# A change to a kernel

A Trainium2 kernel in raw Bass. Each change is traced through the code before it is run; then its result is given, and at the end why.

## The inputs

From the reference program:

~~~python
kernel_name = 'mk_lm_tower_d1_tok_ids256_r4_1c4cf9'
~~~

The reference program's inputs, by name, type and shape:

~~~text
x: int32 [8, 256]
L0_tok_byte_embed: float32 [64, 32]
L0_tok_channel_embed: float32 [4, 32]
L0_tok_start_token: float32 [32]
L0_tok_in_w: float32 [64, 32]
L0_tok_in_b: float32 [64]
L0_tok_conv_w: float32 [6, 64, 64, 3]
L0_tok_conv_b: float32 [6, 64]
L0_tok_pw_w: float32 [6, 64, 64]
L0_tok_pw_b: float32 [6, 64]
L0_tok_out1_w: float32 [64, 64]
L0_tok_out1_b: float32 [64]
L0_tok_out2_w: float32 [64, 64]
L0_tok_out2_b: float32 [64]
L0_attn_Q: float32 [8, 64, 64]
L0_attn_E: float32 [8, 64, 64]
L0_ffn_ln1_w: float32 [64]
L0_ffn_ln2_w: float32 [64]
L0_ffn_wq: float32 [64, 64]
L0_ffn_wk: float32 [32, 64]
L0_ffn_wv: float32 [32, 64]
L0_ffn_wo: float32 [64, 64]
L0_ffn_router_w: float32 [8, 64]
L0_ffn_w1: float32 [8, 170, 64]
L0_ffn_w2: float32 [8, 64, 170]
L0_ffn_w3: float32 [8, 170, 64]
~~~

## The kernel

This version passes the check below. Parts that the changes do not touch are left out, as marked.

~~~python
import concourse.bass as bass
from concourse import mybir
from contextlib import ExitStack
import numpy as np
B, T, C, V, EMB = 8, 256, 64, 64, 32
LAYERS, TAPS, PAD = 6, 3, 64
HEADS = 8
NH, NKV, HD = 4, 2, 16
NE, HID, MAIN = 8, 170, 128
REM = HID - MAIN
PAIRS, TILES, P = 4, 16, 128
RC = 3
# ... lines 13 to 19 left out
def tower(nc, x, tcn_w, tcn_b, out2_b, emb, in_b, attn_q, attn_e, qkv_w, wo_t, ln1, ln2, router,
# ... lines 21 to 24 left out
    AX = mybir.AxisListType.X
    NBLK = 3 * LAYERS + LAYERS + 2
    ctx = ExitStack()
    with ctx:
# ... lines 29 to 32 left out
        banks = ctx.enter_context(nc.psum_tensor("bank", [P, 8, 512], f32))
        bank = [banks[:, i, :] for i in range(8)]
        NQ = NBLK - 2
        NW, NX = NQ * C + 2 * P, 4 * (PAD + T)
        early = sb("early", [P, TILES * 6 * P // 2])
        Wq = early[:, 0:NQ * C].rearrange("p (n o) -> p n o", o=C)
        Wb = early[:, NQ * C:NW].rearrange("p (n o) -> p n o", o=P)
# ... lines 40 to 50 left out
        ids = idx[0:B, 0, :]
        embp = sb("embp", [EMB + 1, 2 * V + 2])
        embc = sb("embc", [EMB + 1, 2, V])
        inw2 = sb("inw2", [EMB + 1, 2, C])
        startc = sb("startc", [EMB + 1, 1])
        table = sb("table", [P, P])
        identf = sb("identf", [P, P])
# ... lines 58 to 74 left out
        ew = sb("ew", [P, 4, C])
# ... lines 76 to 88 left out
        ewx = sb("ewx", [P, 2, 4, C], f16)
        xf = sb("xf", [P, TILES, C])
        hx = sb("hx", [P, TILES, C])
# ... lines 92 to 94 left out
        NWO = NH * C + NH
# ... lines 96 to 103 left out
        selb = qst_row[0:B, 0:4 * P].rearrange("p (a c) -> p a c", c=P)
        idsb = qst_row[0:B, 4 * P:4 * P + T]
# ... lines 106 to 124 left out
        w2h = sb("w2h", [P, 2, NE, C], f16)
        w2xh = sb("w2xh", [P, 2, NE, C], f16)
        w2in = hTs[:, :, :].rearrange("p a b -> p (a b)").bitcast(f32)
        w2s = w2in[:, 0:NE * C].rearrange("p (e c) -> p e c", c=C)
        w2x = w2in[:, NE * C:2 * NE * C].rearrange("p (e c) -> p e c", c=C)
        x2 = idx[:, :, :].rearrange("p a b -> p (a b)").bitcast(f32).rearrange("p (g c) -> p g c", c=C)
# ... lines 131 to 137 left out
        moe = qst[:, :, :, :, :, :].rearrange("p a b c d e -> p (a b c d e)")[:, 0:4 * 2 * NE * C].bitcast(f32) \
            .rearrange("p (k t e c) -> p k t e c", k=NE // 2, t=4, e=2)
        fin = L
        names = ["ld_tok", "ld_emb", "ld_tcn0", "ld_tcn1", "ld_lns", "ld_attn", "ld_ffn", "ld_w1", "ld_w3", "ld_w2", "stored", "wlow_ready", "high_cast", "lns_ready",
# ... lines 142 to 148 left out
                 "parts2_ready", "v_ready", "split_ready", "stk_ps", "stk_ready", "p1_ps", "max_ready", "nms_ready",
                 "nmT_ps", "nmT_ready", "p2_ps", "exp2_ready", "y_ps", "yT_ready", "wo_ps", "x2_ready", "ym_ready",
                 "ss_ready", "r2_ready", "fs_ready", "fsplit_ready", "trf_ps", "fTs_ready", "rt_ps", "rexp_in",
                 "rexp_ready", "gate_ready", "a_ps", "b_ps", "sil_ready", "hh_ready", "w2_ps", "mix_ready",
                 "sum_ps", "added", "fin_ready", "wts_ready", "w1cast", "w2_scaled", "w2_cast", "hx_ready", "hi_ready", "lo_ready",
# ... lines 154 to 163 stand in the diff
        lP = bank[7][:, 256:288].rearrange("p (a e) -> p a e", a=4)
        sumP, recP = bank[7][:, 288:292], bank[7][:, 292:296]
        def stack_bank(g):
# ... lines 167 to 169 left out
        def _(sp):
# ... lines 171 to 173 left out
            tw = tcn_w.rearrange("c (n o) -> c n o", o=C)
# ... lines 175 to 205 left out
            for half in range(2):
# ... lines 207 to 209 left out
                tt = cos_t.rearrange("(a p) c -> p a c", a=2)
                sp.dma_start(cos4[:, 2 * half:2 * half + 2, :], tt).then_inc(S["ld_ffn"], 16)
                tt = sin_t.rearrange("(a p) c -> p a c", a=2)
                sp.dma_start(sin4[:, 2 * half:2 * half + 2, :], tt).then_inc(S["ld_ffn"], 16)
            sp.wait_ge(S["bd_zero"], 2)
            for n_ in range(NH):
                sp.dma_start(wo_sb[32 * n_:32 * n_ + HD, C * n_:C * n_ + C],
                             wo_t[HD * n_:HD * n_ + HD, :]).then_inc(S["ld_ffn"], 16)
            ov = out.rearrange("(hf p) (tt q) c -> q p hf tt c", hf=2, tt=2)
            for i in range(2 * PAIRS):
                sp.wait_ge(S["fin_ready"], i + 1)
# ... lines 221 to 223 left out
        def _(pool):
            n = [0]
            def link(ins):
                n[0] += 1
                ins.then_inc(S["gchain"], 1)
                pool.wait_ge(S["gchain"], n[0])
# ... lines 230 to 253 left out
            nc.gpsimd.affine_select(out=wo_sb[:, NH * C:NWO], in_=wo_sb[:, NH * C:NWO],
# ... lines 255 to 257 left out
            link(nc.gpsimd.memset(identf[:, :], 0.0))
            link(nc.gpsimd.affine_select(out=identf[:, :], in_=identf[:, :], compare_op=ALU.not_equal, fill=1.0,
                                         base=0, pattern=[[-1, P]], channel_multiplier=1))
            const(nc.gpsimd.tensor_copy(ident16[:, :], identf[:, :]))
            const(nc.gpsimd.tensor_copy(identb[:, :], identf[:, :]))
# ... lines 263 to 322 left out
            def head_sum(b):
                pool.wait_ge(S["ym_ready"], 2 * b + 2)
                m = ym[:, b % 2, :, :, :]
                link(nc.gpsimd.tensor_tensor(m[:, :, 0:2, :], m[:, :, 0:2, :], m[:, :, 2:4, :], ALU.add))
                link(nc.gpsimd.tensor_tensor(m[:, :, 0, :], m[:, :, 0, :], m[:, :, 1, :], ALU.add))
                nc.gpsimd.tensor_tensor(x2[:, 2 * b:2 * b + 2, :], m[:, :, 0, :], xf[:, 2 * b:2 * b + 2, :],
                                        ALU.add).then_inc(S["x2_ready"], 1)
                pool.wait_ge(S["x2_ready"], b + 1)
            def both_rows(p):
                g4 = slice(4 * p, 4 * p + 4)
                nc.gpsimd.tensor_tensor(hx[:, g4, :], h[:, g4, :], x2[:, g4, :], ALU.add).then_inc(S["hx_ready"], 1)
                pool.wait_ge(S["hx_ready"], p + 1)
            def low_part(u):
                n_, i = u // CH, u % CH
                pool.wait_ge(S["hi_ready"], u + 1)
                if n_:
                    pool.wait_ge(S["w2_ps"], 16 * (n_ - 1) + 4 * FREED[i] + 4)
                nc.gpsimd.tensor_tensor(hhx[:, i, 1, :], hh[:, u % RING, :], hhx[:, i, 0, :],
                                        ALU.subtract).then_inc(S["lo_ready"], 1)
                pool.wait_ge(S["lo_ready"], u + 1)
# ... lines 343 to 349 stand in the diff
                d_ = qst[:, p % 2, :, :, :, :]
                q_, k_ = slice(0, 4), slice(4, 6)
                link(nc.gpsimd.tensor_copy(d_[:, :, :, 0, :], r6))
                link(nc.gpsimd.tensor_tensor(t6, r6, d_[:, :, :, 0, :], ALU.subtract))
                link(nc.gpsimd.tensor_copy(d_[:, :, q_, 3, :], t6[:, :, q_, :]))
                link(nc.gpsimd.tensor_copy(d_[:, :, k_, 1, :], t6[:, :, k_, :]))
                link(nc.gpsimd.tensor_tensor(d_[:, :, q_, 5, :], t6[:, :, q_, :], d_[:, :, q_, 3, :], ALU.subtract))
                link(nc.gpsimd.tensor_tensor(d_[:, :, k_, 2, :], t6[:, :, k_, :], d_[:, :, k_, 1, :], ALU.subtract))
                for i, (heads, dst, src) in enumerate(((q_, 1, 0), (q_, 2, 0), (q_, 4, 3), (k_, 3, 0), (k_, 5, 0),
# ... lines 359 to 365 stand in the diff
                                        ALU.subtract).then_inc(S["o_low"], 1)
                pool.wait_ge(S["o_low"], g + 1)
            for g in range(TILES):
# ... lines 369 to 387 left out
            pair_parts(2)
            for b in range(1, B):
# ... lines 390 to 395 stand in the diff
                    third_root(RMS_SQUARE[b])
                head_sum(b - 1)
                if b % 2 == 0:
# ... lines 399 to 415 stand in the diff
            def conv_gelu(l, s):
                act.wait_ge(S["conv_ps"], 2 * l + s + 1)
# ... lines 418 to 537 left out
            def stacked(g):
                act.wait_ge(S["stk_ps"], g + 1)
                nc.scalar.copy(qkT[:, g, :, :].rearrange("p a b -> p (a b)"),
                               bank[stack_bank(g)][0:96, 0:384].bitcast(bf16)).then_inc(S["stk_ready"], 1)
# ... lines 542 to 551 left out
            for g in range(TILES):
# ... lines 553 to 574 left out
                if p == PAIRS - 1:
                    stacked(s)
# ... lines 577 to 593 left out
            def router_exp(p):
                act.wait_ge(S["rexp_in"], p + 1)
# ... lines 596 to 598 left out
            for b in range(B - 1):
# ... lines 600 to 602 left out
                    h_rows(3)
                if (b, 0) in STACK_B:
                    stacked(STACK_B[b, 0])
# ... lines 606 to 611 stand in the diff
                if (b, 2) in STACK_B:
                    stacked(STACK_B[b, 2])
            probs(B - 1, 0)
            y_rows(B - 2)
            probs(B - 1, 1)
            probs(B - 1, 2)
            router_exp(0)
            router_exp(1)
            def high_part(u):
                n_, i = u // CH, u % CH
                act.wait_ge(S["hh_ready"], u + 1)
                if n_:
                    act.wait_ge(S["w2_ps"], 16 * (n_ - 1) + 4 * FREED[i] + 4)
                nc.scalar.copy(hhx[:, i, 0, :], hh[:, u % RING, :]).then_inc(S["hi_ready"], 1)
# ... lines 626 to 636 stand in the diff
                if u >= 2:
                    act.wait_ge(S["hh_ready"], u - 1)
                nc.scalar.activation(sil[:, u % 2, :], bank[A_BANK[u % 2]][:, :], ACT.Silu,
# ... lines 640 to 644 left out
        def _(dve):
            n = [0]
            def link(ins):
                n[0] += 1
                ins.then_inc(S["vchain"], 1)
                dve.wait_ge(S["vchain"], n[0])
# ... lines 651 to 658 left out
            link(V_.tensor_scalar(embc[0:EMB, :, :], embp[0:EMB, 0:V].unsqueeze(1).to_broadcast([EMB, 2, V]),
                                  embp[0:EMB, 2 * V:2 * V + 1], None, ALU.add))
            link(V_.tensor_copy(inw2[:, :, :], embp[:, V:2 * V].unsqueeze(1).to_broadcast([EMB + 1, 2, C])))
            V_.tensor_tensor(startc[0:EMB, :], embp[0:EMB, 2 * V + 1:2 * V + 2], embp[0:EMB, 2 * V:2 * V + 1],
                             ALU.add).then_inc(S["embc_ready"], 1)
# ... lines 664 to 673 left out
            def residual(l, s):
# ... lines 675 to 677 left out
                V_.tensor_tensor(x_, x_, hid2[:, 2 * s:2 * s + 2, :], ALU.add).then_inc(S["x_ready"], 1)
            def last_residual(p):
# ... lines 680 to 682 left out
                V_.tensor_tensor(Xp[:, p, PAD:PAD + T], Xp[:, p, PAD:PAD + T], hid2[:, p, :], ALU.add) \
                    .then_inc(S["x_ready"], 1)
            def split16(hi, lo, src, scale, scratch):
                link(V_.tensor_scalar(scratch, src, scale, None, ALU.mult))
                link(V_.tensor_copy(hi, scratch))
                link(V_.tensor_tensor(lo, scratch, hi, ALU.subtract))
            def low(hi_, lo_, src, scale):
                return V_.scalar_tensor_tensor(lo_, src, scale, hi_, ALU.mult, ALU.subtract)
# ... lines 691 to 728 left out
            def logits_out(p):
                g4 = slice(4 * p, 4 * p + 4)
                dve.wait_ge(S["logits_ps"], p + 1)
                (V_.tensor_tensor(L[:, g4, :].rearrange("p (hf tt) v -> p tt hf v", hf=2),
                                      bank[4 + p][:, 0:256].rearrange("p (tt hf v) -> p tt hf v", tt=2, hf=2),
                                      b2bc[:, :].unsqueeze(1).unsqueeze(1).to_broadcast([P, 2, 2, V]), ALU.add)
                 .then_inc(S["logits_read"], 1))
            def ln0_a(p):
                g4 = slice(4 * p, 4 * p + 4)
                dve.wait_ge(S["logits_read"], p + 1)
                link(V_.tensor_reduce(stat[:, 2, g4], L[:, g4, :], AX, ALU.max))
# ... lines 740 to 742 left out
            def centre(p, src, c_, q_, at, ready):
                g4 = slice(4 * p, 4 * p + 4)
                link(V_.tensor_reduce(stat[:, 2, g4], src, AX, ALU.add))
                link(V_.scalar_tensor_tensor(c_, bc4(stat[:, 2, g4]), -1.0 / V, src, ALU.mult, ALU.add))
                link(V_.tensor_tensor(q_, c_, c_, ALU.mult))
                link(V_.tensor_reduce(stat[:, 9, g4], q_, AX, ALU.add))
                V_.tensor_scalar(stat[:, at, g4], stat[:, 9, g4], 1.0 / V, 1e-5, ALU.mult, ALU.add) \
# ... lines 750 to 752 left out
            def exp_sum(p):
                dve.wait_ge(S["exp_ready"], p + 1)
                V_.tensor_reduce(stat[:, 0, 4 * p:4 * p + 4], ex[:, p % 2, :, :], AX, ALU.add) \
                    .then_inc(S["lsum_ready"], 1)
            def ln0_c(p):
# ... lines 758 to 763 left out
                V_.tensor_tensor(s2[:, p % 2, :, :, :], cen[:, p % 2, :, :].unsqueeze(2).to_broadcast([P, 4, 2, V]),
                                 stat[:, 4, g4].unsqueeze(2).unsqueeze(2).to_broadcast([P, 4, 2, V]), ALU.mult) \
                    .then_inc(S["s_ready"], 1)
            def mask_omega(g):
# ... lines 768 to 770 left out
                V_.tensor_tensor(om[:, g % 2, :].rearrange("p (a t) -> p a t", t=64),
                                 bank[4][:, :].rearrange("p (a t) -> p a t", t=64),
                                 trimul[:, :].unsqueeze(1).to_broadcast([P, 8, 64]), ALU.mult) \
                    .then_inc(S["om_ready"], 1)
            def ln2_a(p):
# ... lines 776 to 778 left out
                V_.tensor_tensor(h[:, g4, :], h[:, g4, :], bank[7][:, 0:256].rearrange("p (a c) -> p a c", a=4),
                                 ALU.add).then_inc(S["h2_ready"], 1)
# ... lines 781 to 800 left out
            def rotary(p):
                dve.wait_ge(S["qkv_ps"], p + 1)
                if p == 3:
                    dve.wait_ge(S["parts2_ready"], 6)
# ... lines 805 to 815 left out
                V_.tensor_tensor(rope[:, :, :], qk, rot[:, :, :], ALU.add).then_inc(S["v_ready"], 1)
                dve.wait_ge(S["v_ready"], p + 1)
            def exact_parts(p):
                if p >= 2:
                    dve.wait_ge(S["stk_ps"], 4 * (p - 1))
                r6 = rope[:, :, :].rearrange("p a (n e) -> p a n e", e=HD)
                t6 = rot[:, :, :].rearrange("p a (n e) -> p a n e", e=HD)
                d_ = qst[:, p % 2, :, :, :, :]
                link(V_.tensor_copy(d_[:, :, :, 0, :], r6))
                link(V_.tensor_tensor(t6, r6, d_[:, :, :, 0, :], ALU.subtract))
                link(V_.tensor_copy(d_[:, :, 0:4, 3, :], t6[:, :, 0:4, :]))
                link(V_.tensor_copy(d_[:, :, 4:6, 1, :], t6[:, :, 4:6, :]))
            def exact_parts_end(p):
                t6 = rot[:, :, :].rearrange("p a (n e) -> p a n e", e=HD)
                d_ = qst[:, p % 2, :, :, :, :]
                V_.tensor_tensor(d_[:, :, 0:4, 5, :], t6[:, :, 0:4, :], d_[:, :, 0:4, 3, :], ALU.subtract)
                V_.tensor_tensor(d_[:, :, 4:6, 2, :], t6[:, :, 4:6, :], d_[:, :, 4:6, 1, :], ALU.subtract)
                V_.tensor_copy(d_[:, :, 0:4, 1, :], d_[:, :, 0:4, 0, :])
                V_.tensor_copy(d_[:, :, 0:4, 2, :], d_[:, :, 0:4, 0, :])
                V_.tensor_copy(d_[:, :, 0:4, 4, :], d_[:, :, 0:4, 3, :])
                V_.tensor_copy(d_[:, :, 4:6, 3, :], d_[:, :, 4:6, 0, :])
                V_.tensor_copy(d_[:, :, 4:6, 5, :], d_[:, :, 4:6, 0, :])
                V_.tensor_copy(d_[:, :, 4:6, 4, :], d_[:, :, 4:6, 1, :]).then_inc(S["split_ready"], 1)
                dve.wait_ge(S["split_ready"], min(p, 2) + 1)
# ... lines 840 to 861 left out
            for g in range(TILES):
# ... lines 863 to 885 left out
                if s == 3:
# ... lines 887 to 890 left out
                    if p == 2:
                        exact_parts(0)
                        exact_parts_end(0)
            def row_max(b):
                for u in range(3):
                    dve.wait_ge(S["p1_ps"], 3 * b + u + 1)
                    g, h0, nh = (2 * b, 0, 4) if u == 0 else (2 * b + 1, 2 * (u - 1), 2)
                    V_.tensor_reduce(nmx[:, g, h0:h0 + nh],
                                     bank[3 + (3 * b + u) % 2][:, :].rearrange("p (n s) -> p n s", n=nh),
                                     AX, ALU.max, negate=True).then_inc(S["max_ready"], 1)
# ... lines 901 to 915 left out
            def share(g):
# ... lines 917 to 920 left out
                link(V_.reciprocal(rec[:, g, :], bank[2][:, NH * C:NWO]))
                V_.tensor_tensor(ym[:, b % 2, g % 2, :, :], bank[2][:, 0:NH * C].rearrange("p (n c) -> p n c", n=NH),
                                 rec[:, g, :].unsqueeze(2).to_broadcast([P, NH, C]), ALU.mult) \
                    .then_inc(S["ym_ready"], 1)
            def rms_square(p):
                g4 = slice(4 * p, 4 * p + 4)
                dve.wait_ge(S["x2_ready"], 2 * p + 2)
                link(V_.tensor_tensor(sqr[:, p % 2, :, :], x2[:, g4, :], x2[:, g4, :], ALU.mult))
                link(V_.tensor_reduce(stat[:, 10, g4], sqr[:, p % 2, :, :], AX, ALU.add))
                V_.tensor_scalar(stat[:, 7, g4], stat[:, 10, g4], 1.0 / C, 1e-6, ALU.mult, ALU.add) \
                    .then_inc(S["ss_ready"], 1)
            def rms_rows(p):
# ... lines 933 to 936 left out
                V_.tensor_tensor(s2[:, p % 2, :, 0, :], x2[:, g4, :], bc4(stat[:, 8, g4]), ALU.mult) \
# ... lines 938 to 944 left out
            def router_in(p):
# ... lines 946 to 950 left out
                link(V_.tensor_reduce(stat[:, 10, g4], ps, AX, ALU.max))
                V_.tensor_tensor(l_, ps, b8(stat[:, 10, g4]), ALU.subtract).then_inc(S["rexp_in"], 1)
            def ranks(p):
                dve.wait_ge(S["rexp_ready"], p + 1)
                if p == 0:
                    dve.wait_ge(S["yT_ready"], B)
# ... lines 957 to 962 left out
                link(V_.tensor_tensor(geP, geP, low, ALU.mult))
            def ranks_end(p):
                g4 = slice(4 * p, 4 * p + 4)
                link(V_.tensor_tensor(geP, geP, gt[:, :, :, :], ALU.max))
                link(V_.tensor_reduce(gate[:, g4, :], geP, AX, ALU.add))
            def gates(p):
                g4 = slice(4 * p, 4 * p + 4)
                link(V_.scalar_tensor_tensor(gate[:, g4, :], gate[:, g4, :], 1.5, lP, ALU.is_lt, ALU.mult))
                link(V_.tensor_reduce(sumP, lP, AX, ALU.add))
                link(V_.tensor_reduce(stat[:, 9, g4], gate[:, g4, :], AX, ALU.add))
                link(V_.scalar_tensor_tensor(stat[:, 9, g4], sumP, 1e-9, stat[:, 9, g4], ALU.mult, ALU.add))
                link(V_.reciprocal(recP, stat[:, 9, g4]))
                V_.scalar_tensor_tensor(gate[:, g4, :], gate[:, g4, :], 1.0 / (HH_SCALE * FFN_SCALE),
                                        b8(recP), ALU.mult, ALU.mult) \
                    .then_inc(S["gate_ready"], 1)
                dve.wait_ge(S["gate_ready"], p + 1)
# ... lines 979 to 995 stand in the diff
                    router_rows(1, 1)
                    router_in(1)
                if b >= 1:
                    share(2 * b - 2)
                if b + 1 < B:
                    max_out(b + 1)
                if b == 6:
                    router_in(0)
                if b == 1:
# ... lines 1005 to 1012 stand in the diff
                    share(2 * b - 1)
                if b == 2:
# ... lines 1015 to 1020 left out
            def weights_of(n_, k, tt):
                return gate[:, 4 * n_ + tt.start:4 * n_ + tt.stop, 2 * k:2 * k + 2].unsqueeze(3) \
                    .to_broadcast([P, tt.stop - tt.start, 2, C])
# ... lines 1024 to 1029 stand in the diff
            def mix_add(n_, k):
                tt, b_ = slice(0, 4), DOWN_BANK[1]
                dve.wait_ge(S["w2_ps"], 16 * n_ + 4 * k + 4)
                link(V_.tensor_tensor(downs(b_, tt), downs(b_, tt), weights_of(n_, k, tt), ALU.mult))
# ... lines 1034 to 1061 stand in the diff
            for u in range(PAIRS * CH):
                n_, i = u // CH, u % CH
                dve.wait_ge(S["sil_ready"], u + 1)
# ... lines 1065 to 1067 left out
                V_.scalar_tensor_tensor(hh[:, u % RING, :], bank[B_BANK[u % 2]][:, :], HH_SCALE / FFN_SCALE,
                                        sil[:, u % 2, :], ALU.mult, ALU.mult).then_inc(S["hh_ready"], 1)
                if u in (1, 2):
                    share(TILES - 3 + u)
# ... lines 1072 to 1096 stand in the diff
                        ranks(p_)
                    if u == second:
                        ranks_end(p_)
                    if u == third:
                        gates(p_)
            mix(PAIRS - 1, 2, DOWN_BANK[0])
            mix(PAIRS - 1, 3, DOWN_BANK[1], slice(0, 2))
# ... lines 1104 to 1107 left out
        def _(pe):
            def mm(out_, l_, r_, a, z, skip=False):
                return nc.tensor.matmul(out_, l_, r_, start=a, stop=z, skip_group_check=skip)
            pads = Xp[:, :, 0:PAD].bitcast(bf16)
            def keep_busy(n_, b_):
                for _i in range(n_):
                    mm(bank[b_][:, :].rearrange("p (a t) -> p a t", a=4), pads[:, 0, :], pads, True, True)
# ... lines 1115 to 1118 left out
            for p in range(PAIRS):
                mm(bank[6 + p // 2][:, T * (p % 2) + 1:T * (p % 2) + T], selb[:, p, :], idsb[:, 1:T], True, True) \
                    .then_inc(S["ids_ps"], 1)
            pe.wait_ge(S["embc_ready"], 1)
            mm(bank[4][:, 0:64], embc[:, :, :].rearrange("p a b -> p (a b)"), embp[:, V:2 * V], True, True)
            mm(bank[4][:, 64:65], inw2[:, :, :].rearrange("p a b -> p (a b)"), startc[:, :], True, True) \
# ... lines 1125 to 1127 left out
            for p in range(PAIRS):
                pe.wait_ge(S["onehot_ready"], p + 1)
                mm(bank[p][:, 1:T], table[:, :], onehot[:, p, 1:T], True, True).then_inc(S["emb_ps"], 1)
            lo_, hi_ = slice(0, 64), slice(64, P)
            def conv(l, s):
# ... lines 1133 to 1137 left out
                for k in range(TAPS):
                    at = PAD - (TAPS - 1 - k) * 2 ** l
                    w, a, z = (TAPS + 1) * l + k, k == 0, k == TAPS - 1
                    for rows_, b_ in ((lo_, 2 * s), (hi_, 2 * s + 1)):
                        for cols_, t_ in ((lo_, 2 * s), (hi_, 2 * s + 1)):
                            r = mm(bank[b_][cols_, 0:T], Wq[rows_, w, :], Xp[rows_, t_, at:at + T], a, z, True)
                r.then_inc(S["conv_ps"], 1)
            def pointwise(l, s):
# ... lines 1146 to 1148 left out
                for rows_, b_ in ((lo_, 4 + 2 * s), (hi_, 5 + 2 * s)):
                    for cols_, t_ in ((lo_, 2 * s), (hi_, 2 * s + 1)):
                        r = mm(bank[b_][cols_, 0:T], Wq[rows_, (TAPS + 1) * l + TAPS, :], hid1[rows_, t_, :], True, True, True)
                r.then_inc(S["pw_ps"], 1)
            def out1(p):
# ... lines 1154 to 1157 left out
                mm(bank[p][:, 0:T], Wb[:, 0, :], Xp[:, p, PAD:PAD + T], True, True) \
                    .then_inc(S["out1_ps"], 1)
            def logits(p):
                pe.wait_ge(S["out_gelu"], p + 1)
                for tt in range(2):
                    r = mm(bank[4 + p][:, P * tt:P * tt + P], hid1[:, p, P * tt:P * tt + P], Wb[:, 1, :],
# ... lines 1164 to 1187 left out
            def prep(p):
# ... lines 1189 to 1195 left out
                for a in range(4):
                    r = nc.tensor.transpose(bank[0][:, P * a:P * a + P],
                                            s2[:, p % 2, a, :, :].rearrange("p a b -> p (a b)"), identf[:, :])
# ... lines 1199 to 1204 left out
            def outer_sums(p):
                pe.wait_ge(S["sTs_ready"], p + 1)
                pe.wait_ge(S["twice_ready"], p + 1)
                for hf in range(2):
                    for k in range(3):
# ... lines 1210 to 1212 left out
                        for i, (a, rows, x_, w_) in enumerate(prods):
                            r = mm(o, shl[0:rows, p % 2, a, 2 * x_:2 * x_ + 2, :].rearrange("p a b -> p (a b)"),
                                   shl[0:rows, p % 2, a, 1 + w_, :], i == 0, i == len(prods) - 1)
                r.then_inc(S["M_ps"], 1)
            def query(p, a):
# ... lines 1218 to 1224 left out
                for w in range(2):
                    r = mm(bank[2 + a % 2][:, :], qwh[:, w, a, :], rhs, w == 0, w == 1)
                r.then_inc(S["q_ps"], 1)
            def omega(g):
# ... lines 1229 to 1235 left out
                for cc in range(2):
                    t0 = P * (g % 4) + 64 * cc
                    r = mm(bank[4][:, 256 * cc:256 * cc + 256].rearrange("p (a t) -> p a t", a=4),
                           bdT[:, 2 * g + cc, :], qT[:, p % 2, :, t0:t0 + 64], True, True)
                r.then_inc(S["om_ps"], 1)
            def attend(g):
# ... lines 1242 to 1249 left out
                for cc in range(2):
# ... lines 1251 to 1253 left out
                    r = mm(o, bdS[:, 2 * g + cc, :], om[:, g % 2, 256 * cc:256 * cc + 256], True, k == 0)
                    if k:
                        r = mm(o.rearrange("p (a t) -> p a t", a=4), bdM[:, g // 2, k - 1, :],
                               qT[:, p % 2, :, t0:t0 + 64], False, True)
                r.then_inc(S["o_ps"], 1)
            def project(g):
# ... lines 1260 to 1264 left out
                for a in range(4):
                    for n, (x_, w_) in enumerate(((0, 0), (0, 1), (1, 0))):
                        r = mm(bank[7][:, 64 * (g % 4):64 * (g % 4) + 64], oTx[:, g % 2, x_, a, :], ewx[:, w_, a, :],
                               a == 0 and n == 0, a == 3 and n == 2)
                r.then_inc(S["e_ps"], 1)
            def rows(p):
# ... lines 1271 to 1274 left out
                before = (("logits_read", 2), ("v_ready", 1), ("q_ready", TILES), ("nmT_ready", 4))[p]
# ... lines 1276 to 1281 left out
            def qkv(p):
                pe.wait_ge(S["hTs_ready"], p + 1)
                if p == 0:
                    pe.wait_ge(S["wts_ready"], 2)
                for a in range(4):
                    for w in range(2):
                        r = mm(bank[QKV_BANK[p]][:, P * a:P * a + P], hTs[:, 4 * p + a, :], qkvh[:, w, :],
                               w == 0, w == 1)
# ... lines 1290 to 1299 stand in the diff
                    pe.wait_ge(S["stk_ready"], g - 1 if g < 4 else g)
                for n_ in range(6):
                    r = nc.tensor.transpose(bank[stack_bank(g)][0:96, 64 * n_:64 * n_ + 64].bitcast(bf16),
                                            qst[:, p % 2, g % 4, n_, :, :].rearrange("p a b -> p (a b)"),
                                            identb[:, :])
                r.then_inc(S["stk_ps"], 1)
            def scores_for_max(b, u):
                pe.wait_ge(S["stk_ready"], 2 * b + (1 if u == 0 else 2))
                U = 3 * b + u
                if U == 0:
                    pe.wait_ge(S["consts"], 14)
                    pe.wait_ge(S["q_ready"], TILES)
                if U == 1:
                    pe.wait_ge(S["om_ready"], TILES)
                if U >= 2:
                    pe.wait_ge(S["max_ready"], U - 1)
                o = bank[3 + U % 2]
                if u == 0:
                    mm(o[:, :], identb[:, :], mask_t[:, :, :].rearrange("p a b -> p (a b)"), True, False)
                    for n_ in range(NH):
                        r = mm(o[:, P * n_:P * n_ + P], qkT[:, 2 * b, n_, :], qkT[:, 2 * b, NH + n_ // 2, :],
                               False, n_ == NH - 1)
                else:
                    for i in range(2):
                        n_ = 2 * (u - 1) + i
                        mm(o[:, T * i:T * i + T].rearrange("p (a s) -> p a s", a=2),
                           qkT[:, 2 * b + 1, n_, :], qkT[:, 2 * b:2 * b + 2, NH + n_ // 2, :], True, False)
                        r = mm(o[:, T * i + P:T * i + T], identb[:, :], mask_t[:, 0, :], False, True)
                r.then_inc(S["p1_ps"], 1)
            def max_rows(b):
                pe.wait_ge(S["nms_ready"], b + 1)
                if b:
                    pe.wait_ge(S["nmT_ready"], b)
                if b == 0:
                    pe.wait_ge(S["stk_ready"], 3)
                if b == 4:
                    pe.wait_ge(S["v_ready"], PAIRS)
                for a in range(2):
                    r = nc.tensor.transpose(bank[0][:, 64 * a:64 * a + 64].bitcast(bf16), nms[:, b % 2, a, :],
                                            identb[:, :])
                r.then_inc(S["nmT_ps"], 1)
            def scores_shifted(b, u):
                pe.wait_ge(S["nmT_ready"], b + 1)
                U = 3 * b + u
                if U == 0:
                    pe.wait_ge(S["v_ready"], 2)
                if U == 1:
                    pe.wait_ge(S["o_ready"], TILES)
                if U >= 2:
                    pe.wait_ge(S["exp2_ready"], U - 1)
                o = bank[5 + U % 2]
                if u < 2:
                    for i in range(2):
                        n_ = 2 * u + i
                        ov_ = o[:, T * i:T * i + T].rearrange("p (a s) -> p a s", a=2)
                        mm(ov_, qkT[:, 2 * b, NH + n_ // 2, :], qkT[:, 2 * b:2 * b + 2, n_, :], True, False)
                        mm(ov_, selh[:, n_, :], nmT[:, b % 2, :, :], False, False)
                        r = mm(o[:, T * i:T * i + P], identb[:, :], mask_s[:, 0, :], False, True)
                else:
                    mm(o[:, :], identb[:, :], mask_s[:, :, :].rearrange("p a b -> p (a b)"), True, False)
                    for n_ in range(NH):
                        ov_ = o[:, P * n_:P * n_ + P]
                        mm(ov_, selh[:, n_, :], nmT[:, b % 2, 1, :], False, False)
                        r = mm(ov_, qkT[:, 2 * b + 1, NH + n_ // 2, :], qkT[:, 2 * b + 1, n_, :],
                               False, n_ == NH - 1)
                r.then_inc(S["p2_ps"], 1)
            def values(b):
                pe.wait_ge(S["exp2_ready"], 3 * b + 3)
                pe.wait_ge(S["v_ready"], b // 2 + 1)
                if b == 0:
                    pe.wait_ge(S["h2_ready"], PAIRS)
                else:
                    pe.wait_ge(S["yT_ready"], b)
                for n_ in range(NH):
                    o = bank[7][32 * n_:32 * n_ + 32, 0:T]
                    c0 = T * (n_ % 2)
                    mm(o, vaug[:, 2 * b, n_ // 2, :], pT[:, b % 2, n_ // 2, c0:c0 + T], True, False)
                    r = mm(bank[7][32 * n_:32 * n_ + 32, P:T], vaug[:, 2 * b + 1, n_ // 2, :],
                           pT[:, b % 2, 2, P * n_:P * n_ + P], False, True)
                r.then_inc(S["y_ps"], 1)
            def out_rows(b, a):
# ... lines 1381 to 1384 left out
                else:
                    pe.wait_ge(S["v_ready"], 3)
                    pe.wait_ge(S["ld_ffn"], 12 * 16)
                mm(bank[2][:, 0:NWO], yT[:, b % 2, P * a:P * a + P], wo_sb[:, :], True, True) \
                    .then_inc(S["wo_ps"], 1)
            def f_transposed(p, b_):
# ... lines 1391 to 1393 left out
                elif p == 1:
                    pe.wait_ge(S["rexp_in"], 1)
                elif p == 2:
# ... lines 1397 to 1402 stand in the diff
                r.then_inc(S["trf_ps"], 1)
            def routed(p, b_):
                pe.wait_ge(S["fTs_ready"], p + 1)
                c_ = ROUTE_BANK[p][1]
                for a in range(4):
                    for w in range(2):
                        r = mm(bank[b_][:, c_ + NE * a:c_ + NE * a + NE], fTs[:, 4 * p + a, :], rwh[:, w, :], w == 0,
# ... lines 1410 to 1423 left out
            for g in range(TILES):
# ... lines 1425 to 1445 left out
                if s == 1 and p >= 2:
                    qkv(p - 2)
                if p == PAIRS - 1:
# ... lines 1449 to 1468 stand in the diff
                stack_at(b, 0)
                if b == 3:
                    qkv(3)
                if b == 6:
                    f_transposed(0, 1)
                scores_shifted(b, 0)
                if b >= 1:
                    out_rows(b - 1, 0)
                scores_shifted(b, 1)
                if b == 6:
                    routed(0, 1)
                max_rows(b + 1)
                stack_at(b, 1)
                scores_shifted(b, 2)
# ... lines 1483 to 1485 left out
            scores_shifted(B - 1, 0)
            f_transposed(1, 1)
            values(B - 2)
            scores_shifted(B - 1, 1)
            scores_shifted(B - 1, 2)
            out_rows(B - 2, 0)
            routed(1, 1)
            def down(n_, k, t_):
# ... lines 1494 to 1497 left out
                if v >= 2:
                    pe.wait_ge(S["added" if k % 2 else "mix_ready"], v // 2)
                if v == 0:
                    pe.wait_ge(S["exp2_ready"], 3 * B)
                if v == 1:
                    pe.wait_ge(S["rexp_in"], 2)
                c = slice(P * t_, P * t_ + P)
                b_ = bank[DOWN_BANK[k % 2]]
# ... lines 1506 to 1509 left out
                for j, es in groups.items():
                    o = b_[:, P * t_ + C * (es[0] % 2):P * t_ + C * (es[-1] % 2) + C]
                    for n, (x_, w_) in enumerate(parts):
                        mm(o, hhx[:, PLACE[NE + j], x_, c],
                           w2xh[:, w_, es[0]:es[-1] + 1, :].rearrange("p e c -> p (e c)"), n == 0, False)
                    for e in es:
                        o = b_[:, P * t_ + C * (e % 2):P * t_ + C * (e % 2) + C]
                        for n, (x_, w_) in enumerate(parts):
                            r = mm(o, hhx[:, PLACE[e], x_, c], w2h[:, w_, e, :], False, e == es[-1] and n == 2)
                r.then_inc(S["w2_ps"], 1)
            def last_high():
                pe.wait_ge(S["hi_ready"], PAIRS * CH)
                pe.wait_ge(S["added"], 2 * PAIRS - 1)
                pe.wait_ge(S["gate_ready"], PAIRS)
                for t_ in range(4):
                    c, o = slice(P * t_, P * t_ + P), bank[(DOWN_BANK[1], 7)[t_ // 2]][:, P * t_:P * t_ + P]
                    for w_ in range(2):
                        mm(o, hhx[:, PLACE[NE + 2], 0, c], w2xh[:, w_, NE - 2:NE, :].rearrange("p e c -> p (e c)"),
                           t_ % 2 == 0 and w_ == 0, False)
                        for e in range(2):
                            mm(o[:, C * e:C * e + C], hhx[:, PLACE[NE - 2 + e], 0, c], w2h[:, w_, NE - 2 + e, :], False,
                               False)
            def last_low(t_):
                pe.wait_ge(S["lo_ready"], PAIRS * CH)
                c, o = slice(P * t_, P * t_ + P), bank[(DOWN_BANK[1], 7)[t_ // 2]][:, P * t_:P * t_ + P]
                mm(o, hhx[:, PLACE[NE + 2], 1, c], w2xh[:, 0, NE - 2:NE, :].rearrange("p e c -> p (e c)"), False, False)
                for e in range(2):
# ... lines 1537 to 1542 stand in the diff
                    pe.wait_ge(S["added"], 2 * PAIRS - 1)
                    pe.wait_ge(S["fin_ready"], 2 * PAIRS - 2)
                    pe.wait_ge(S["sil_ready"], PAIRS * CH)
                else:
                    pe.wait_ge(S["mix_ready"], 2 * PAIRS + (0 if k == 2 else i + 1))
                for e in range(2):
                    r = mm(bank[(SUM_BANK, A_BANK[0])[i]][:, 0:2 * C].rearrange("p (t c) -> p t c", c=C), identf[:, :],
                           moe[:, k, tt, e, :], k == 0 and e == 0, k == 3 and e == 1)
                if k == 3:
                    r.then_inc(S["sum_ps"], 1)
            for u in range(PAIRS * CH):
# ... lines 1554 to 1557 left out
                for w_, banks_, read, done in ((w1h, A_BANK, "sil_ready", "a_ps"), (w3h, B_BANK, "hh_ready", "b_ps")):
                    if u == 0:
                        pe.wait_ge(S["wlow_ready"], 2)
                        pe.wait_ge(S["nmT_ready" if w_ is w1h else "max_ready"], B if w_ is w1h else 3 * B)
                    if u == 1 and w_ is w3h:
                        pe.wait_ge(S["exp2_ready"], 3 * B - 1)
                    if u >= 2:
                        pe.wait_ge(S[read], u - 1)
                    for w in range(2):
                        r = mm(bank[banks_[u % 2]][:, :], w_[:, w, ORDER[i], :], rhs, w == 0, w == 1)
                    r.then_inc(S[done], 1)
                if u == 0:
                    out_rows(B - 2, 1)
                    values(B - 1)
                if u == 1:
# ... lines 1573 to 1585 stand in the diff
                    down(n_ - 1, 2, 3)
# ... lines 1587 to 1592 stand in the diff
                if i == 5:
                    down(n_, 0, 0)
                    down(n_, 0, 1)
# ... lines 1596 to 1601 stand in the diff
                if i == 9:
                    down(n_, 1, 2)
                    down(n_, 1, 3)
# ... lines 1605 to 1617 left out
def kernel(**inputs):
# ... lines 1619 to 1628 left out
    tcn_w = cat(layers.reshape(C, -1), t["tok_out1_w"].T, t["tok_out2_w"].T)
# ... lines 1630 to 1639 left out
    arrs = {
        "x": a["x"], "tcn_w": tcn_w, "tcn_b": tcn_b, "out2_b": t["tok_out2_b"][None, :], "emb": emb,
        "in_b": t["tok_in_b"][None, :],
        "attn_q": t["attn_Q"].transpose(1, 0, 2).reshape(C, HEADS * C),
# ... lines 1644 to 1658 left out
    args.append(nc.dram_tensor("out_0_dram", (B, T, C), _mybir.dt.float32, kind="ExternalOutput").ap())
# ... lines 1660 to 1662 left out
~~~

## The check

Each version is built for the chip and then run in the instruction-level simulator with its race detector on. The run must end, and the outputs must be finite and agree with the reference within bounds. A version can fail by a data race, a semaphore race, a deadlock, NaN or inf, wrong values, a read of memory that it has not written, or a refusal by the build. The simulator fills memory that was never written with NaN and refuses most reads of bytes that still belong to an earlier tile. The race detector takes semaphore waits and drains, with what follows from them, as order. Queue order serves between TensorE's matmuls and transposes, except in the row-tile case below; on another engine it does not order a compute instruction's write after an earlier compute instruction's read, whatever the distance. It also counts as data races, when nothing orders them, two engines on one PSUM bank and 32-partition quadrant, reads included; two matmuls from different row tiles of one tiling mode into one bank and quadrant; and two Pool instructions in which different Q7 cores both read or both write the same 16 partitions, the cores being counted from each operand's start partition. A wait on an engine's compute instruction covers its earlier compute instructions. Most reads of SBUF or PSUM bytes last written under another tensor's name are refused, padding included.

## Change 1, to the kernel above

~~~diff
--- before.py
+++ after.py
@@ -154,10 +154,10 @@
                  "wt_zero_low", "wt_zero_high"]
         S = {n: sem(n) for n in names}
         QKV_BANK = (5, 5, 2, 0)
-        STACK_B = {(0, 1): 4, (0, 2): 5, (1, 0): 6, (1, 1): 7, (2, 1): 8, (2, 2): 9, (3, 0): 10, (3, 1): 11, (4, 1): 12, (4, 2): 13,
+        STACK_B = {(1, 0): 6, (1, 1): 7, (2, 1): 8, (2, 2): 9, (3, 0): 10, (3, 1): 11, (4, 1): 12, (4, 2): 13,
                    (5, 0): 14, (5, 1): 15}
         RMS_SQUARE, RMS_ROWS = {4: 0, 5: 1, 7: 2}, {5: 0, 6: 1, 8: 2}
-        GATE_STEPS = ((4, 5, 6), (13, 14, 16), (21, 22, 24), (25, 26, 27))
+        GATE_STEPS = ((3, 4, 6), (14, 15, 16), (25, 26, 27), (30, 31, 34))
         ROUTE_BANK = ((1, 0), (1, 0), (2, 256), (2, 288))
         A_BANK, B_BANK, DOWN_BANK, SUM_BANK = (0, 4), (3, 5), (6, 1), 2
         geP = bank[7][:, 0:256].rearrange("p (a i j) -> p a i j", a=4, j=NE)
@@ -343,7 +343,7 @@
             variance_root(0)
             variance_root(1)
             def pair_parts(p):
-                pool.wait_ge(S["v_ready"], 3)
+                pool.wait_ge(S["v_ready"], p + 1)
                 pool.wait_ge(S["stk_ps"], 4 * (p - 1))
                 r6 = rope[:, :, :].rearrange("p a (n e) -> p a n e", e=HD)
                 t6 = rot[:, :, :].rearrange("p a (n e) -> p a n e", e=HD)
@@ -359,7 +359,7 @@
                                                        (k_, 4, 1))):
                     nc.gpsimd.tensor_copy(d_[:, :, heads, dst, :], d_[:, :, heads, src, :]) \
                         .then_inc(S["parts2_ready"], 1)
-                    pool.wait_ge(S["parts2_ready"], i + 1)
+                    pool.wait_ge(S["parts2_ready"], 6 * (p - 2) + i + 1)
             def low_rows(g):
                 pool.wait_ge(S["o_high"], g + 1)
                 nc.gpsimd.tensor_tensor(oTx[:, g % 2, 1, :, :], oT[:, g % 2, :, :], oTx[:, g % 2, 0, :, :],
@@ -390,6 +390,8 @@
                 if b == 1:
                     variance2_root(3)
                     square2_root(3)
+                if b == 3:
+                    pair_parts(3)
                 if b in RMS_ROWS:
                     third_split(RMS_ROWS[b])
                 if b in RMS_SQUARE and b < B - 1:
@@ -399,17 +401,17 @@
                     both_rows(b // 2 - 1)
             for u in range(PAIRS * CH):
                 low_part(u)
-                if u == 2:
+                if u == 4:
                     third_root(2)
-                if u == 3:
+                if u == 7:
                     third_split(2)
-                if u == 4:
+                if u == 10:
                     head_sum(B - 1)
-                if u == 6:
+                if u == 13:
                     third_root(3)
-                if u == 8:
+                if u == 16:
                     third_split(3)
-                if u == 12:
+                if u == 24:
                     both_rows(3)
         @block.scalar
         def _(act):
@@ -606,6 +608,9 @@
                 if b == 6:
                     f_rows(0, 1)
                 for u in range(3):
+                    if u == 2 and b == 0:
+                        stacked(4)
+                        stacked(5)
                     if u == 2 and (b, 1) in STACK_B:
                         stacked(STACK_B[b, 1])
                     probs(b, u)
@@ -626,11 +631,11 @@
             for u in range(PAIRS * CH):
                 if u == 1:
                     y_rows(B - 1)
-                if u == 7:
+                if u == 11:
                     f_rows(2, SUM_BANK)
-                if u == 13:
+                if u == 21:
                     f_rows(3, SUM_BANK)
-                if u == 20:
+                if u == 24:
                     router_exp(2)
                     router_exp(3)
                 act.wait_ge(S["a_ps"], u + 1)
@@ -979,17 +984,15 @@
             row_max(0)
             exact_parts(1)
             max_out(0)
+            exact_parts_end(1)
             for b in range(B):
                 if b + 1 < B:
                     row_max(b + 1)
                 if b == 0:
-                    exact_parts_end(1)
                     rotary(2)
                     ln2_a(3)
                 if b == 3:
                     rotary(3)
-                if b == 4:
-                    exact_parts_end(3)
                 if b in RMS_ROWS:
                     rms_rows(RMS_ROWS[b])
                 if b == 7:
@@ -1005,8 +1008,6 @@
                     ln2_b(3)
                 if b == 2:
                     ln2_c(3)
-                if b == 3:
-                    exact_parts(3)
                 if b in RMS_SQUARE:
                     rms_square(RMS_SQUARE[b])
                 if b >= 1:
@@ -1024,6 +1025,8 @@
             def downs(b_, tt):
                 return bank[b_][:, :].rearrange("p (t e c) -> p t e c", t=4, e=2)[:, tt, :, :]
             def mix(n_, k, b_, tt=slice(0, 4)):
+                if n_:
+                    dve.wait_ge(S["sum_ps"], 2 * (n_ - 1) + k // 2 + 1)
                 dve.wait_ge(S["w2_ps"], 16 * n_ + 4 * k + tt.stop)
                 V_.tensor_tensor(moe[:, k, tt, :, :], downs(b_, tt), weights_of(n_, k, tt), ALU.mult) \
                     .then_inc(S["mix_ready"], 1)
@@ -1034,28 +1037,15 @@
                 dve.wait_ge(S["mix_ready"], 2 * n_ + k // 2 + 1)
                 V_.tensor_tensor(moe[:, k - 1, :, :, :], downs(b_, tt), moe[:, k - 1, :, :, :], ALU.add) \
                     .then_inc(S["added"], 1)
-            def weigh_add(n_):
-                tt = slice(0, 4)
-                dve.wait_ge(S["w2_ps"], 16 * n_ + 16)
-                link(V_.tensor_tensor(downs(DOWN_BANK[1], tt), downs(DOWN_BANK[1], tt), weights_of(n_, 3, tt), ALU.mult))
-                dve.wait_ge(S["mix_ready"], 2 * n_ + 2)
-                link(V_.tensor_tensor(downs(DOWN_BANK[1], tt), downs(DOWN_BANK[1], tt), moe[:, 2, :, :, :], ALU.add))
-            def add_first(n_):
-                dve.wait_ge(S["added"], 2 * n_ + 1)
-                link(V_.tensor_tensor(downs(DOWN_BANK[1], slice(0, 4)), downs(DOWN_BANK[1], slice(0, 4)), moe[:, 0, :, :, :], ALU.add))
-            def add_halves(n_):
-                V_.tensor_reduce(bank[SUM_BANK][:, 0:256].rearrange("p (t c) -> p t c", c=C),
-                                 bank[DOWN_BANK[1]][:, :].rearrange("p (t e c) -> p t c e", t=4, e=2), AX, ALU.add) \
-                    .then_inc(S["added"], 1)
             def result(n_):
                 g4 = slice(4 * n_, 4 * n_ + 4)
                 dve.wait_ge(S["hx_ready"], PAIRS)
-                dve.wait_ge(S["added"], 2 * n_ + 2)
+                dve.wait_ge(S["sum_ps"], 2 * n_ + 2)
                 V_.tensor_tensor(fin[:, g4, :], bank[SUM_BANK][:, 0:256].rearrange("p (t c) -> p t c", c=C),
                                  hx[:, g4, :], ALU.add).then_inc(S["fin_ready"], 2)
             def last_result(i):
                 g2 = slice(TILES - 4 + 2 * i, TILES - 2 + 2 * i)
-                dve.wait_ge(S["sum_ps"], 1 + i)
+                dve.wait_ge(S["sum_ps"], 2 * PAIRS - 1 + i)
                 V_.tensor_tensor(fin[:, g2, :], bank[(SUM_BANK, A_BANK[0])[i]][:, 0:128]
                                  .rearrange("p (t c) -> p t c", c=C), hx[:, g2, :], ALU.add) \
                     .then_inc(S["fin_ready"], 1)
@@ -1072,25 +1062,21 @@
                 if n_ and i == 1:
                     mix(n_ - 1, 2, DOWN_BANK[0])
                 if n_ and i == 4:
-                    weigh_add(n_ - 1)
-                if n_ and i == 5:
-                    add_first(n_ - 1)
-                if n_ and i == 6:
-                    add_halves(n_ - 1)
+                    mix_add(n_ - 1, 3)
                 if n_ and i == 8:
                     result(n_ - 1)
                 if i == 7:
                     mix(n_, 0, DOWN_BANK[0])
                 if i == 10:
                     mix_add(n_, 1)
-                if u == 4:
+                if u == 7:
                     rms_rows(2)
-                if u == 8:
+                if u == 12:
                     router_in(2)
                     rms_square(3)
-                if u == 10:
+                if u == 16:
                     rms_rows(3)
-                if u == 14:
+                if u == 22:
                     router_in(3)
                 for p_, (first, second, third) in enumerate(GATE_STEPS):
                     if u == first:
@@ -1290,10 +1276,10 @@
                 r.then_inc(S["qkv_ps"], 1)
             def stack(g):
                 p = g // 4
-                if p == 2:
-                    pe.wait_ge(S["parts2_ready"], 6)
+                if p >= 2:
+                    pe.wait_ge(S["parts2_ready"], 6 * (p - 1))
                 else:
-                    pe.wait_ge(S["split_ready"], min(p, 2) + 1)
+                    pe.wait_ge(S["split_ready"], p + 1)
                 if g < 2:
                     pe.wait_ge(S[("bdT_ready", "M_ready")[g]], PAIRS)
                 else:
@@ -1397,6 +1383,7 @@
                     pe.wait_ge(S["ym_ready"], TILES)
                 else:
                     pe.wait_ge(S["rexp_in"], 3)
+                    pe.wait_ge(S["fin_ready"], 2)
                 for a in range(4):
                     r = nc.tensor.transpose(bank[b_][:, 64 * a:64 * a + 64].bitcast(f16),
                                             shl[:, p % 2, a, 1:3, :].rearrange("p a b -> p (a b)"), ident16[:, :])
@@ -1449,20 +1436,27 @@
                     stack(s)
             scores_for_max(0, 0)
             scores_for_max(0, 1)
+            scores_for_max(0, 2)
             project(TILES - 1)
-            scores_for_max(0, 2)
             rows(2)
-            qkv(2)
             def stack_at(b, place):
                 if (b, place) in STACK_B:
                     stack(STACK_B[b, place])
-            for b in range(B - 1):
+            scores_for_max(1, 0)
+            qkv(2)
+            max_rows(0)
+            scores_for_max(1, 1)
+            scores_shifted(0, 0)
+            scores_shifted(0, 1)
+            stack(4)
+            scores_for_max(1, 2)
+            stack(5)
+            scores_shifted(0, 2)
+            max_rows(1)
+            for b in range(1, B - 1):
                 scores_for_max(b + 1, 0)
-                if b == 0:
-                    max_rows(0)
                 scores_for_max(b + 1, 1)
-                if b >= 1:
-                    values(b - 1)
+                values(b - 1)
                 if b == 3:
                     rows(3)
                 scores_for_max(b + 1, 2)
@@ -1537,6 +1531,17 @@
                     r = mm(o[:, C * e:C * e + C], hhx[:, PLACE[NE - 2 + e], 1, c], w2h[:, 0, NE - 2 + e, :], False,
                            t_ % 2 == 1 and e == 1)
                 r.then_inc(S["w2_ps"], 1)
+            def sum_up(n_, k):
+                if n_ < 2 and k == 0:
+                    pe.wait_ge(S["rexp_in"], 3 + n_)
+                if n_ and k == 0:
+                    pe.wait_ge(S["fin_ready"], 2 * n_)
+                pe.wait_ge(S["added"], 2 * n_ + k // 2 + 1)
+                for e in range(2):
+                    r = mm(bank[SUM_BANK][:, 0:4 * C].rearrange("p (t c) -> p t c", c=C), identf[:, :],
+                           moe[:, k, :, e, :],
+                           k == 0 and e == 0, k == 2 and e == 1)
+                r.then_inc(S["sum_ps"], 1)
             def last_sum(k, i):
                 tt = slice(2 * i, 2 * i + 2)
                 if k == 0:
@@ -1573,13 +1578,13 @@
                     out_rows(B - 1, 0)
                 if u == 2:
                     out_rows(B - 1, 1)
-                if u == 6:
+                if u == 10:
                     f_transposed(2, SUM_BANK)
-                if u == 8:
+                if u == 12:
                     routed(2, SUM_BANK)
-                if u == 12:
+                if u == 20:
                     f_transposed(3, SUM_BANK)
-                if u == 14:
+                if u == 22:
                     routed(3, SUM_BANK)
                 if n_ and i == 0:
                     down(n_ - 1, 2, 2)
@@ -1587,6 +1592,7 @@
                 if n_ and i == 2:
                     down(n_ - 1, 3, 0)
                     down(n_ - 1, 3, 1)
+                    sum_up(n_ - 1, 0)
                 if n_ and i == 3:
                     down(n_ - 1, 3, 2)
                     down(n_ - 1, 3, 3)
@@ -1596,6 +1602,8 @@
                 if i == 6:
                     down(n_, 0, 2)
                     down(n_, 0, 3)
+                    if n_:
+                        sum_up(n_ - 1, 2)
                 if i == 8:
                     down(n_, 1, 0)
                     down(n_, 1, 1)
~~~

### Trace

1. The hunks in order.
- STACK_B loses (0,1) and (0,2); GATE_STEPS becomes (3,4,6), (14,15,16), (25,26,27), (30,31,34).
- Pool `pair_parts` waits `v_ready` p+1 and `parts2_ready` 6(p-2)+i+1. A call `pair_parts(3)` is added at b=3.
- Pool u-steps: third_root(2) 2→4, third_split(2) 3→7, head_sum(B-1) 4→10, third_root(3) 6→13, third_split(3) 8→16, `both_rows(3)` 12→24.
- ACT: `stacked(4)` and `stacked(5)` before probs(0,2); f_rows(2) 7→11, f_rows(3) 13→21, router_exp(2) and (3) 20→24.
- DVE prologue: exact_parts_end(1) moves before the b loop; exact_parts(3) and its end go.
- DVE `mix` gains a `sum_ps` wait; weigh_add, add_first and add_halves go; `result` waits `sum_ps`; `last_result` waits 2*PAIRS-1+i.
- DVE u-steps: `mix_add(n_-1, 3)` at i=4; rms_rows(2) at 7, router_in(2) and rms_square(3) at 12, rms_rows(3) at 16, router_in(3) at 22.
- PE: `stack` waits; a `fin_ready` 2 wait in f_transposed for p=3; a re-ordered b=0 section; new `sum_up` into bank 2; routing at u=10, 12, 20, 22.

2. Prologue and stacking. Does PE's new b=0 order block? `scores_for_max(1, 0)` has U=3 and waits `max_ready` 2 and `stk_ready` 3; pair 0 is stacked in the last pair's loop. `scores_shifted(0, 0)` waits `nmT_ready` 1 and `v_ready` 2. DVE's max_out(0) comes before its b loop, and rotary(2) needs qkv_ps 3 from `qkv(2)`, issued earlier on PE. `stack(4)` waits `split_ready` 2, now supplied before the b loop. `stack(5)` needs `stk_ready` 5, supplied by `stacked(4)` after probs(0,1), whose scores PE has already issued. `scores_shifted(0, 2)` comes later on PE and probs(0,2) later on ACT. No cycle appears here.

3. `pair_parts(3)`. Pool at b=3 waits `v_ready` 4, from DVE rotary(3) at b=3. That needs qkv_ps 4, from PE `qkv(3)` at b=3, after `stack_at(3, 0)`, that is stack(10). stack(10) needs `parts2_ready` 6, already given by `pair_parts(2)`. Pool also waits `stk_ps` 8, given by stack(7) at b=1. stack(12) at b=4 waits `parts2_ready` 12, from `pair_parts(3)`. The counts 7..12 match 6*(3-2)+i+1. The stacked data of pair 1 in qst[1] has been read before the overwrite. This closes.

4. Size of CH. The printed groups have one remainder chunk for three experts: REM is 42, RC is 3, and the last, `PLACE[NE + 2]`, covers `NE - 2:NE`. So there are 8 main chunks and 3 remainder chunks, CH = 11, and PAIRS*CH = 44. The definition is left out, but `i == 10` is used and GATE_STEPS ends at 34, which agree with 11.

5. Gates. gates(0) at u=6 comes before mix(0,0) at u=7. gates(1) at 16 comes before mix(1,0) at u=18. gates(2) at 27 comes before mix(2,0) at 29; gates(3) at 34 before 40. router_exp(2) and (3) at ACT u=24 need `rexp_in` 4 from DVE u=22, and ranks(2) at u=25 needs the exp from u=24. These close.

6. Bank 2 accumulation. `sum_up(n, 0)` starts at u=13, 24, 35 and `sum_up(n, 2)` ends at u=17, 28, 39. Does another starting matmul in bank 2 clear its bits between? f_transposed and routed fall at 10, 12, 20, 22, all outside those intervals. The PSUM page of the Trainium skill says a `first_mm` clears the whole bank over the quadrants written, so the interval matters, and it is kept. `sum_up(0, 0)` waits `rexp_in` 3, after router_in(2) has read bank 2. f_transposed(3) waits `fin_ready` 2, after result(0) has read the sum.

7. The moe reuse. mix(1,0) at u=18 waits `sum_ps` 1, from PE u=13. mix(1,2) at u=23 waits 2, from u=17. mix_add(0,3) at DVE u=15 gives `added` 2 for `sum_up(0, 2)`. This closes.

8. Pair 2 and 3 routing. Pool third_root(2) at u=4, DVE rms_rows(2) at 7, Pool third_split(2) at 7, PE transpose at 10, ACT copy at 11, PE routed at 12, DVE router_in(2) at 12. Pool head_sum(7) at 10 feeds rms_square(3) at 12, third_root(3) at 13, rms_rows(3) at 16, third_split(3) at 16. Each step follows its supplier, so this closes.

9. `hx_ready`. It is raised only by `both_rows(p)`, once each. In the b loop, b=2, 4, 6 call both_rows(0), (1), (2), leaving the value 3. The fourth increment comes from `if u == 24: both_rows(3)`, after `low_part(24)`. Who waits for 4? `result` keeps `dve.wait_ge(S["hx_ready"], PAIRS)`, and `if n_ and i == 8: result(n_ - 1)` first runs at n_=1, i=8, so at u=19. Was this met before? Yes: both_rows(3) stood at Pool u=12, needing only hh 13.

10. Does Pool reach u=24 while DVE is stopped at u=19? DVE has then issued `hh_ready` increments up to 20. Pool's `low_part(20)` waits `pool.wait_ge(S["hi_ready"], u + 1)`, which is 21. ACT's `high_part(20)` waits `act.wait_ge(S["hh_ready"], u + 1)`, which is 21. That increment belongs to DVE's u=20 body, behind the blocked wait in result(0). Pool therefore stops at low_part(20) and both_rows(3) is never issued. The cycle is DVE u=19 → Pool u=24 → ACT high_part → DVE u=20. Waits stop the queue in program order, so no timing escapes it.

11. Would a different CH avoid it? With any CH of at least 11 and below 16, i=8 of n_=1 gives u=CH+8, below 24, and the cycle stands. Eleven chunks is what the indexing shows. Other waits: f_transposed(3) at PE u=20 wants `fin_ready` 2 from that same result(0), so PE stalls as well.

12. Weighing. The stacking, gate and accumulation changes hold where printed. The delay of `both_rows(3)` to u=24, against a wait for all four `hx_ready` at DVE u=19, is a circular wait on every schedule. No race was found in the parts executed before it, although several buffer lines are left out. The forecast is a deadlock.

Verdict before the run: it deadlocks (chance of passing: 3 in 100).

### Result

The version deadlocked.

~~~text
DeadlockException: Deadlock detected!
simulate(): machine quiescent with 14 timeline(s) still parked — deadlock:
  Core 0: PL waits for ACT, ACT waits for PE, PE waits for DVE, DVE waits for PL.
  Core 0: PL is stuck at I-515 (EventSemaphore, just before kernel.py:340): hi_ready (Sem218) is 20 and must be >= 21. ACT I-1187 (TensorCopy, kernel.py:630) would add 1, but comes 4 instructions after I-1181, where ACT is stuck; 23 more instructions would add to it.
  Core 0: ACT is stuck at I-1181 (TensorCopy, kernel.py:594): trf_ps (Sem198) is 3 and must be >= 4. PE I-4482 (Matmult, kernel.py:1388) would add 1, but comes 3 instructions after I-4479, where PE is stuck.
  Core 0: PE is stuck at I-4479 (Matmult, kernel.py:1388): fin_ready (Sem212) is 0 and must be >= 2. DVE I-2156 (TensorTensor, kernel.py:1044) would add 2, but comes 1 instruction after I-2155, where DVE is stuck; 4 more instructions would add to it.
  Core 0: DVE is stuck at I-2155 (EventSemaphore, just before kernel.py:1044): hx_ready (Sem217) is 3 and must be >= 4. PL I-534 (Ten
~~~

## Trying a fix

Steps 9 and 10 found it: `hx_ready` 3 against 4 is `result(0)` waiting for `both_rows(3)`; `hi_ready` 20, `trf_ps` 3 and `fin_ready` 0 close the ring. Pair `n_` needs only `n_ + 1`; `last_result` must then wait for `PAIRS` itself. The message is cut in DVE's line.

~~~diff
--- before.py
+++ after.py
@@ -1040,5 +1040,5 @@
             def result(n_):
                 g4 = slice(4 * n_, 4 * n_ + 4)
-                dve.wait_ge(S["hx_ready"], PAIRS)
+                dve.wait_ge(S["hx_ready"], n_ + 1)
                 dve.wait_ge(S["sum_ps"], 2 * n_ + 2)
                 V_.tensor_tensor(fin[:, g4, :], bank[SUM_BANK][:, 0:256].rearrange("p (t c) -> p t c", c=C),
@@ -1046,4 +1046,5 @@
             def last_result(i):
                 g2 = slice(TILES - 4 + 2 * i, TILES - 2 + 2 * i)
+                dve.wait_ge(S["hx_ready"], PAIRS)
                 dve.wait_ge(S["sum_ps"], 2 * PAIRS - 1 + i)
                 V_.tensor_tensor(fin[:, g2, :], bank[(SUM_BANK, A_BANK[0])[i]][:, 0:128]
~~~

`both_rows(0)` to `both_rows(2)` run in Pool's b loop, so the `hx_ready` waits of `result(0)` to `result(2)` no longer need Pool's u=24. `last_result` follows the fourth increment and regains the order that `result` used to give it. From u=20 on nothing has run yet: bank 2 passes between `sum_up` and pair 3's routing under `fin_ready` and `rexp_in`, and the `sum_ps` counts come to 8. A fault there or in left-out lines remains possible. Chance of passing: 83 in 100.

The patched version passed the check.

The run shows that the waits for `n_ + 1` end the deadlock, since `last_result` comes after the stuck wait; the patched version was not run on a chip. Neither line was tested alone. That `last_result` "must then wait for `PAIRS` itself" is too strict. Its wait for `sum_ps` 7 already follows `both_rows(3)`: Pool waits there for `hx_ready` 4 before its later low parts, and `last_low` waits for `lo_ready` 44 before `w2_ps`, `mix_ready` and `sum_ps` go on. That `result(2)` no longer needs Pool's u=24 holds only for its `hx_ready` wait: it reads a sum over pair 2, whose low parts include `low_part(24)`. "From u=20 on nothing has run yet" is too wide: PE stood in u=20's `f_transposed(3)`, and ACT had reached u=21. The patch cures the fault and keeps the delay. An earlier place for `both_rows(3)` would give up part of that.

## Why change 1 failed

A wait stops its engine's later instructions, so it may not ask for an increment that depends on them. This rule comes from the code. In the passing kernel `both_rows(3)` came right after `low_part(12)`, well before u=19, so a wait for the full count was harmless there. The Trainium skill's page on debugging hangs lists unsatisfiable semaphore waits as a cause of hangs, so a chip would hang too (not run).

The trace in hindsight. The forecast was right, and steps 9 and 10 decided it. Step 10 closes the ring through `high_part(20)` waiting for `hh_ready` 21. That dependency is real, but ACT is parked 4 instructions earlier, on `trf_ps`. Step 11 names the PE stall that the message puts in its ring, but does not join it to ACT. The count of 11 in step 4 rested on a left-out definition; the message bears it out, since 20 increments of `hi_ready`, one more and 23 more make 44. The later pass supports the closures of steps 2, 3 and 5 to 8 under the simulator. Step 11's `fin_ready` wait still stands in the patched version, where `result(0)` can supply it.

To carry over. When a producer is moved later on its engine, check every wait that needs its increment, at the consumer's own place in program order. Ask there whether the producing engine can reach its new place without anything that lies behind that wait.
